# A change to a kernel

A Trainium2 kernel in Tile for eight cores. Each change is traced through the code before it is run; then its result is given, and at the end why.

## The inputs

From the reference program:

~~~python
kernel_name = 'mk_sandwich_d1_jaxref_r8_02f88b'
~~~

The reference program's inputs, by name, type and shape, before any split over the cores:

~~~text
L0_attn_x: bfloat16 [8, 512, 128]
L0_attn_W_in: bfloat16 [128, 128]
L0_attn_W_router: bfloat16 [4, 128]
L0_attn_W_kv: bfloat16 [256, 128]
L0_attn_W_beta: bfloat16 [128, 128]
L0_attn_b_beta: bfloat16 [4, 32]
L0_attn_W_q: bfloat16 [32, 128]
L0_attn_W_out: bfloat16 [128, 32]
L0_ffn_w1_w: bfloat16 [512, 128]
L0_ffn_w1_s: bfloat16 [512]
L0_ffn_w2_w: bfloat16 [512, 128]
L0_ffn_w2_s: bfloat16 [512]
L0_ffn_h1_w: bfloat16 [512, 512]
L0_ffn_h1_s: bfloat16 [512]
L0_ffn_h2_w: bfloat16 [512, 512]
L0_ffn_h2_s: bfloat16 [512]
L0_ffn_w3_w: bfloat16 [128, 512]
L0_ffn_w3_s: bfloat16 [128]
~~~

## The kernel

This version passes the check below.

~~~python
import numpy as np
import concourse.bass as bass
from concourse import mybir
from contextlib import ExitStack
dt = mybir.dt
A = mybir.AluOpType
F = mybir.ActivationFunctionType
AX = mybir.AxisListType.X
T = 512
NB = 4
NS = 32
WS = [96, 96, 96, 104, 120]
WO = [0, 96, 192, 288, 392]
NW = len(WS)
WM = max(WS)
G = 4
PC = 24
HD = 10
f32, f16, bf16 = dt.float32, dt.float16, dt.bfloat16
def input_shard_spec():
    return {"L0_attn_x": (("core_a", "core_b", "hbm"), None, None)}
def _const(nc, pool, name, arr):
    arr = np.ascontiguousarray(arr, dtype=np.float32)
    src = nc.inline_tensor(arr)
    t = pool.tile(list(arr.shape), f32, name=name)
    nc.gpsimd.dma_start(t[:], src[:])
    return t
def kernel(tc, ins, outs):
    nc = tc.nc
    x_in = ins["L0_attn_x"]
    g = lambda k: ins[k][:]
    V, S, PE, GP, SP = nc.vector, nc.scalar, nc.tensor, nc.gpsimd, nc.sync
    with ExitStack() as es:
        cst = es.enter_context(tc.sbuf_pool(name="cst", bufs=1))
        big = es.enter_context(tc.sbuf_pool(name="big", bufs=1))
        dram = es.enter_context(tc.tile_pool(name="dram", bufs=1, space=bass.MemoryType.DRAM))
        sps = es.enter_context(tc.psum_pool(name="sps", bufs=1))
        mps = es.enter_context(tc.psum_pool(name="mps", bufs=2))
        hps = es.enter_context(tc.psum_pool(name="hps", bufs=1))
        rps = [sps.tile([128, 512], f32, name=f"ps{k}")[:, 0:NS] for k in range(2)]
        def bank(dtype=f32, name="bank"):
            return mps.tile([128, 2048 // (4 if dtype == f32 else 2)], dtype, name=name)
        def pbank(dtype=f32):
            return bank(dtype, "pbank")
        p128 = np.arange(128)
        cc0 = 128
        misc = np.zeros((128, 128 + 120 + 122 + 1 + 16), np.float32)
        misc[:, 0:128] = np.eye(128)
        misc[:120, 128:248] = np.arange(120)[:, None] <= np.arange(120)[None, :]
        misc[:, 248:370] = np.arange(122)[None, :]
        misc[:, 370] = p128
        misc[:, 371:387] = (np.arange(4)[None, :] < np.arange(4)[:, None]).reshape(1, 16)
        miscf = _const(nc, cst, "miscf", misc)
        ident = miscf[:, 0:128]
        iotap = miscf[:, 370:371]
        trimask = miscf[:, 371:387]
        m16 = cst.tile([128, 370], f16, name="m16")
        V.tensor_copy(m16[:], miscf[:, 0:370])
        ident16 = m16[:, 0:128]
        tri16 = m16[:, 128:248]
        iota0 = m16[:, 248:370]
        identb = cst.tile([128, 128], bf16, name="identb")
        V.tensor_copy(identb[:], ident)
        Mt = [big.tile([128, WM // 2, 2, 128], f16, name=f"M{h}") for h in range(2)]
        hist = big.tile([128, WM + 1, NS], f16, name="hist")
        histT = big.tile([128, 128, NS], f16, name="histT")
        Slast = big.tile([128, NS], f16, name="Slast")
        xres = big.tile([WM, NW, 128], bf16, name="xres")
        woT = big.tile([128, 128], f32, name="woT")
        w1s = big.tile([128, 1, 512], bf16, name="w1s")
        w2s = big.tile([128, 1, 512], bf16, name="w2s")
        h1s = big.tile([128, 4, 512], bf16, name="h1s")
        h2s = big.tile([128, 4, 512], bf16, name="h2s")
        w3s = big.tile([128, 4, 128], f16, name="w3s")
        w3r = big.tile([128, 4, 128], bf16, name="w3r")
        s3b = big.tile([128, 128], bf16, name="s3b")
        scb = big.tile([128, 4, 4], bf16, name="scb")
        scf = big.tile([128, 4, 4], f32, name="scf")
        hs1 = big.tile([128, 4], f32, name="hs1")
        s12 = big.tile([128, 4], f32, name="s12")
        wkvT = big.tile([128, NB, 64], bf16, name="wkvT")
        wbT = big.tile([128, 128], bf16, name="wbT")
        bb = big.tile([128, 128], bf16, name="bb")
        qtok = big.tile([WM, NW, NS], f32, name="qtok")
        smh = big.tile([WM, NW, NB], f32, name="smh")
        act = big.tile([WM, NW, NB], f16, name="act")
        uw16 = big.tile([WM, NW, NB], f16, name="uw16")
        xtok = big.tile([WM, NW, 128], f16, name="xtok")
        mine = big.tile([WM, NW, 128], bf16, name="mine")
        halfm = big.tile([128, 4], f32, name="halfm")
        neghalf = big.tile([128, 4], f32, name="neghalf")
        V.memset(halfm[:], 0.5)
        V.memset(neghalf[:], -0.5)
        warm = big.tile([128, 1], f32, name="warm")
        GP.tensor_tensor(warm[:], halfm[:, 0:1], halfm[:, 0:1], op=A.pow)
        scrA = [dram.tile([NB, W, 2, NS], f16, name=f"scrA{w}") for w, W in enumerate(WS)]
        scrB = [dram.tile([NB, W, 2, NS], f16, name=f"scrB{w}") for w, W in enumerate(WS)]
        hd = [dram.tile([128, 128, NS], f16, name=f"hd{k}") for k in range(2)]
        sv = {}
        def rsqrt(pool, var, P, n, nm, eps=1e-5):
            v = pool.tile([128, n], f32, name=nm + "v")
            r = pool.tile([128, n], f32, name=nm + "r")
            GP.tensor_scalar(v[0:P], var, eps, None, op0=A.add)
            sv["pow"] = GP.tensor_tensor(r[0:P], v[0:P], neghalf[0:P, 0:n], op=A.pow)
            return r
        with tc.sbuf_pool(name="pro", bufs=1) as pro:
            xs = pro.tile([128, 4, 128], bf16, name="xs")
            SP.dma_start(out=xs[:], in_=x_in[0].rearrange("(c p) d -> p c d", p=128))
            wnat = pro.tile([128, 5, 128], bf16, name="wnat")
            S.dma_start(out=wnat[:, 0], in_=g("L0_attn_W_in")[:, :])
            S.dma_start(out=wnat[:, 1:3], in_=g("L0_attn_W_kv").rearrange("(a p) d -> p a d", p=128))
            S.dma_start(out=wnat[:, 3], in_=g("L0_attn_W_beta")[:, :])
            SP.dma_start(out=wnat[0:32, 4], in_=g("L0_attn_W_q")[:, :])
            SP.dma_start(out=wnat[32:36, 4], in_=g("L0_attn_W_router")[:, :])
            wout = pro.tile([128, 32], bf16, name="wout")
            SP.dma_start(out=wout[:], in_=g("L0_attn_W_out")[:, :])
            S.dma_start(out=bb[:], in_=g("L0_attn_b_beta").rearrange("n i -> (n i)").partition_broadcast(128))
            st = pro.tile([128, 4, 6], f32, name="st")
            mv = pro.tile([128, 4, 2], f32, name="mv")
            for c in range(4):
                V.bn_stats(st[:, c], xs[:, c])
                V.bn_aggr(mv[:, c], st[:, c])
            rstd = rsqrt(pro, mv[:, :, 1], 128, 4, "rx")
            with tc.issue_after(sv["pow"].ins):
                for h in range(2):
                    GP.memset(Mt[h][:].rearrange("p a b c -> p (a b c)").bitcast(f32), 0.0)
                GP.memset(hist[:], 0.0)
            xh = pro.tile([128, 4, 128], f32, name="xh")
            pxt = bank()
            for c in range(4):
                V.tensor_scalar(xh[:, c], xs[:, c], mv[:, c, 0:1], rstd[:, c : c + 1], op0=A.subtract, op1=A.mult)
                PE.transpose(pxt[:, c * 128 : (c + 1) * 128], xh[:, c], ident)
            xhT = pro.tile([128, 512], f32, name="xhT")
            S.copy(xhT[:], pxt[:])
            winT = pro.tile([128, 128], f32, name="winT")
            wrq = pro.tile([128, 36], f32, name="wrq")
            pwt = bank(bf16)
            for a in range(4):
                PE.transpose(pwt[:, a * 128 : (a + 1) * 128], wnat[:, a], identb[:])
            PE.transpose(pwt[:, 512:548], wnat[0:36, 4], identb[0:36, 0:36])
            V.tensor_copy(winT[:], pwt[:, 0:128])
            V.tensor_scalar(wrq[:], pwt[:, 512:548], 0.5, None, op0=A.mult)
            V.tensor_scalar(
                wkvT[:].rearrange("p n k -> p (n k)"), pwt[:, 128:384], 0.5, None, op0=A.mult
            )
            V.tensor_scalar(wbT[:], pwt[:, 384:512], 0.5, None, op0=A.mult)
            wo4 = pro.tile([128, 4, 32], bf16, name="wo4")
            V.tensor_copy(wo4[:], wout[:].unsqueeze(1).to_broadcast([128, 4, 32]))
            pwo = bank(bf16)
            PE.transpose(pwo[:, 0:128], wo4[:].rearrange("p a b -> p (a b)"), identb[:])
            V.tensor_copy(woT[:], pwo[:, 0:128])
            pxp = bank()
            PE.matmul(pxp[:], winT[:], xhT[:], start=True, stop=True)
            th0 = pro.tile([128, 512], f32, name="th0")
            S.activation(th0[:], pxp[:], F.Tanh, scale=0.5)
            xp = pro.tile([128, 560], f32, name="xp")
            V.memset(xp[:, 512:560], 0.0)
            V.scalar_tensor_tensor(xp[:, 0:512], th0[:], 1.0, pxp[:], op0=A.add, op1=A.mult)
            plq = bank()
            for w in range(NW):
                PE.matmul(
                    plq[0:WM, w * 36 : w * 36 + 36], xp[:, WO[w] : WO[w] + WM], wrq[:], start=True, stop=True
                )
            lq = plq[0:WM, 0 : NW * 36].rearrange("p (w c) -> p w c", c=36)
            lg = pro.tile([WM, NW, 4], f32, name="lg")
            V.tensor_copy(lg[:], lq[:, :, 32:36])
            S.copy(qtok[:], lq[:, :, 0:32])
            for w in range(NW):
                pxk = bank()
                PE.transpose(pxk[0:WM, 0:128], xp[:, WO[w] : WO[w] + WM], ident)
                S.copy(xtok[:, w], pxk[0:WM, 0:128])
            B4 = [WM, NW, 4]
            mx = pro.tile([WM, NW], f32, name="mx")
            V.tensor_reduce(mx[:], lg[:], axis=AX, op=A.max)
            sm = pro.tile(B4, f32, name="sm")
            V.tensor_tensor(sm[:], lg[:], mx[:].unsqueeze(2).to_broadcast(B4), op=A.subtract)
            S.activation(sm[:], sm[:], F.Exp)
            S.activation(warm[0:WM], sm[:, 0, 0:1], F.Gelu)
            sms = pro.tile([WM, NW], f32, name="sms")
            V.tensor_reduce(sms[:], sm[:], axis=AX, op=A.add)
            V.reciprocal(sms[:], sms[:])
            V.tensor_tensor(sm[:], sm[:], sms[:].unsqueeze(2).to_broadcast(B4), op=A.mult)
            V.tensor_scalar(smh[:], sm[:], 0.5, None, op0=A.mult)
            lgm = lg[:].unsqueeze(2).to_broadcast([WM, NW, 4, 4])
            lgn = lg[:].unsqueeze(3).to_broadcast([WM, NW, 4, 4])
            cmp = pro.tile([WM, NW, 4, 4], f32, name="cmp")
            eq = pro.tile([WM, NW, 4, 4], f32, name="eq")
            V.tensor_tensor(cmp[:], lgm, lgn, op=A.is_gt)
            V.tensor_tensor(eq[:], lgm, lgn, op=A.is_equal)
            eqf = eq[:].rearrange("p c n m -> p c (n m)")
            V.tensor_tensor(eqf, eqf, trimask[0:WM].unsqueeze(1).to_broadcast([WM, NW, 16]), op=A.mult)
            V.tensor_tensor(cmp[:], cmp[:], eq[:], op=A.add)
            rk = pro.tile(B4, f32, name="rk")
            V.tensor_reduce(rk[:], cmp[:], axis=AX, op=A.add)
            V.tensor_scalar(act[:], rk[:], 1.5, None, op0=A.is_lt)
            uw = pro.tile(B4, f32, name="uw")
            V.tensor_tensor(uw[:], sm[:], act[:], op=A.mult)
            V.tensor_reduce(sms[:], uw[:], axis=AX, op=A.add)
            V.tensor_scalar(sms[:], sms[:], 1e-8, None, op0=A.add)
            V.reciprocal(sms[:], sms[:])
            V.tensor_tensor(uw16[:], uw[:], sms[:].unsqueeze(2).to_broadcast(B4), op=A.mult)
        wk = es.enter_context(tc.sbuf_pool(name="wk", bufs=2))
        wk1 = es.enter_context(tc.sbuf_pool(name="wk1", bufs=1))
        rot = {
            nm: [wk1.tile([128, NS], f16, name=f"{nm}{k}") for k in range(4)] for nm in ("U", "dZ", "th", "ct")
        }
        pst = es.enter_context(tc.sbuf_pool(name="pst", bufs=1))
        es2 = es.enter_context(ExitStack())
        stp = es2.enter_context(tc.sbuf_pool(name="stp", bufs=2))
        V.memset(Slast[:], 0.0)
        win = {}
        def prep(w):
            W = WS[w]
            WG = W + 1
            d = {}
            win[w] = d
            pcb = pbank()
            pc = pcb[:, 480:484]
            PE.matmul(pc[0:W], tri16[0:W, 0:W], act[0:W, w], start=True, stop=True)
            for n in range(4):
                PE.matmul(
                    pcb[:, n * W : (n + 1) * W],
                    act[0:W, w, n : n + 1].to_broadcast([W, 128]),
                    tri16[0:W, 0:W],
                    start=True,
                    stop=True,
                )
            yield
            posA = wk.tile([WM, 4], f32, name="posA")
            V.tensor_tensor(posA[0:W], pc[0:W], act[0:W, w], op=A.mult)
            pcv = pcb[:, 0 : 4 * W].rearrange("p (n t) -> p n t", n=4)
            cm = wk.tile([1, 1], f32, name="cm")
            ci = wk.tile([1, 1], dt.int32, name="ci")
            V.tensor_reduce(cm[:], pcv[0:1, :, W - 1], axis=AX, op=A.max)
            Gm = wk.tile([WM, 4, WM + 2], f16, name="Gm")
            yield
            d["ci"] = ci
            V.tensor_copy(ci[:], cm[:])
            pos = wk.tile([128, 4 * WM], f16, name="pos", bufs=1)
            S.copy(pos[:, 0 : 4 * W], pcb[:, 0 : 4 * W])
            for n in range(4):
                V.tensor_scalar(
                    Gm[0:W, n, 0:WG], iota0[0:W, 0:WG], posA[0:W, n : n + 1], None, op0=A.is_equal
                )
                yield
            px = pbank()
            for n in range(4):
                PE.matmul(px[:, n * W : n * W + W], xtok[0:W, w], Gm[0:W, n, 1:WG], start=True, stop=True)
            pw = px[:, 480:488].rearrange("p (z n) -> p z n", z=2)
            for n in range(4):
                for z in range(2):
                    PE.matmul(
                        pw[0:W, z, n : n + 1],
                        Gm[0:W, n, 1 - z : 1 - z + W],
                        uw16[0:W, w, n : n + 1],
                        start=True,
                        stop=True,
                    )
            yield
            xc = wk.tile([128, 4 * WM], f16, name="xc")
            S.copy(xc[:, 0 : 2 * W], px[:, 0 : 2 * W])
            oh = wk.tile([128, 4, WM], f16, name="oh", bufs=3)
            d["oh"] = oh
            yield
            S.copy(xc[:, 2 * W : 4 * W], px[:, 2 * W : 4 * W])
            wc = wk.tile([WM, 2, 4], f32, name="wc")
            V.tensor_copy(wc[0:W], pw[0:W])
            yield
            xcn = lambda n: xc[:, n * W : n * W + W]
            pk = pbank()
            for n in range(4):
                PE.matmul(pk[0:W, n * 64 : n * 64 + 64], xcn(n), wkvT[:, n], start=True, stop=True)
            for n in range(4):
                PE.matmul(
                    pk[0:W, 256 + n * 32 : 288 + n * 32],
                    xcn(n),
                    wbT[:, n * 32 : n * 32 + 32],
                    start=True,
                    stop=True,
                )
            wb = wk.tile([WM, 2, 4, 32], f32, name="wb")
            V.tensor_copy(
                wb[0:W].rearrange("p z n i -> p (z n) i"),
                wc[0:W].rearrange("p z n -> p (z n)").unsqueeze(2).to_broadcast([W, 8, 32]),
            )
            yield
            kv = pk[0:W, 0:256].rearrange("p (n k j) -> p n k j", n=4, k=2)
            ksq = wk.tile([WM, 4, 32], f32, name="ksq")
            S.activation(ksq[0:W], kv[:, :, 0], F.Square)
            yield
            ss = wk.tile([WM, 4], f32, name="ss")
            V.tensor_reduce(ss[0:W], ksq[0:W], axis=AX, op=A.add)
            nrm = wk.tile([WM, 4], f32, name="nrm")
            GP.tensor_tensor(nrm[0:W], ss[0:W], halfm[0:W], op=A.pow)
            yield
            zb = wk.tile([WM, 128], f32, name="zb")
            V.tensor_tensor(zb[0:W], pk[0:W, 256:384], bb[0:W], op=A.add)
            yield
            tA = wk.tile([WM, 4, 2, 32], f16, name="tA")
            tB = wk.tile([WM, 4, 2, 32], f16, name="tB")
            S.activation(zb[0:W], zb[0:W], F.Tanh, scale=0.5)
            yield
            z4 = zb[0:W].rearrange("p (n i) -> p n i", n=4)
            V.tensor_scalar(zb[0:W], zb[0:W], 0.5, 0.5, op0=A.mult, op1=A.add)
            S.mul(tB[0:W, :, 0], kv[:, :, 1], -1.0)
            yield
            V.tensor_tensor(tA[0:W, :, 0], z4, wb[0:W, 1], op=A.mult)
            yield
            V.tensor_tensor(tA[0:W, :, 1], z4, tA[0:W, :, 0], op=A.subtract)
            SP.dma_start(
                out=scrA[w][:].rearrange("n p q i -> p n (q i)"), in_=tA[0:W].rearrange("p n q i -> p n (q i)")
            )
            yield
            V.tensor_scalar(nrm[0:W], nrm[0:W], 1e-6, None, op0=A.add)
            yield
            V.reciprocal(nrm[0:W], nrm[0:W])
            yield
            kn = wk.tile([WM, 4, 32], f16, name="kn")
            V.tensor_tensor(kn[0:W], kv[:, :, 0], nrm[0:W].unsqueeze(2).to_broadcast([W, 4, 32]), op=A.mult)
            yield
            S.copy(tB[0:W, :, 1], kn[0:W])
            SP.dma_start(
                out=scrB[w][:].rearrange("n p q i -> p n (q i)"), in_=tB[0:W].rearrange("p n q i -> p n (q i)")
            )
            ptk = pbank(f16)
            PE.transpose(ptk[:, 0:W], kn[0:W].rearrange("p n i -> p (n i)"), ident16[0:W, 0:W])
            ptw = pbank()
            PE.transpose(ptw[:, 0:W], wb[0:W, 0].rearrange("p n i -> p (n i)"), ident[0:W, 0:W])
            yield
            kncol = wk.tile([128, WM], f16, name="kncol")
            wkcol = wk.tile([128, WM], f16, name="wkcol")
            okcol = wk.tile([128, WM], f16, name="okcol")
            wcol = wk.tile([128, WM], f32, name="wcol")
            omw = wk.tile([128, WM], f32, name="omw")
            S.mul(kncol[:, 0:W], ptk[:, 0:W], -1.0)
            S.copy(wcol[:, 0:W], ptw[:, 0:W])
            yield
            V.memset(wkcol[:, 0:1], 0.0)
            V.tensor_tensor(wkcol[:, 1:W], kncol[:, 1:W], wcol[:, 0 : W - 1], op=A.mult)
            GP.tensor_tensor(okcol[:, 0:W], kncol[:, 0:W], wkcol[:, 0:W], op=A.subtract)
            GP.tensor_scalar(omw[:, 0:W], wcol[:, 0:W], -1.0, 1.0, op0=A.mult, op1=A.add)
            d.update(kncol=kncol, wkcol=wkcol, okcol=okcol, wcol=wcol, omw=omw)
            d["bcb"] = wk.tile([128, WM, 2, NS], f16, name="bcb")
            d["KV"] = wk.tile([128, WM, NS], f16, name="KV")
            d["mc"] = {}
            d["ready"] = True
            yield
            for n in range(4):
                V.tensor_scalar(oh[:, n, 0:W], pos[:, n * W : n * W + W], iotap, None, op0=A.is_equal)
                yield
        def fetch(w, a, b):
            d = win[w]
            L = b - a
            stg = stp.tile([128, PC, 2, NS], f16, name="stg", bufs=5)
            d["stg", a] = stg
            for dst, src in ((stg[:, 0:L], scrB[w]), (d["bcb"][:, a:b], scrA[w])):
                for n in range(4):
                    SP.dma_start(
                        out=dst[32 * n : 32 * n + 32].rearrange("p t q i -> p (t q i)"),
                        in_=src[n, a:b].rearrange("t q i -> (t q i)").partition_broadcast(32),
                    )
        def build(w, a, b):
            d = win[w]
            L = b - a
            stg = d["stg", a]
            mc = stp.tile([128, PC, 2, NS], f16, name="mc")
            d["mc"][a] = mc
            h = (L + 1) // 2
            for lo, hi in ((0, h), (h, L)):
                cb = lambda c: c[:, a + lo : a + hi].unsqueeze(2).to_broadcast([128, hi - lo, NS])
                GP.tensor_tensor(d["KV"][:, a + lo : a + hi], stg[:, lo:hi, 0], cb(d["kncol"]), op=A.mult)
                yield
                GP.tensor_tensor(mc[:, lo:hi, 1], stg[:, lo:hi, 1], cb(d["wkcol"]), op=A.mult)
                yield from idle(2)
                GP.tensor_tensor(mc[:, lo:hi, 0], stg[:, lo:hi, 1], cb(d["okcol"]), op=A.mult)
                yield from idle(2)
        def build0(b):
            d = win[0]
            stg = d["stg", 0]
            V.tensor_tensor(
                d["KV"][:, 0:b], stg[:, 0:b, 0], d["kncol"][:, 0:b].unsqueeze(2).to_broadcast([128, b, NS]), op=A.mult
            )
            for E, z, c in ((V, 0, "okcol"), (GP, 1, "wkcol")):
                for n in range(4):
                    sl = slice(32 * n, 32 * n + 32)
                    E.tensor_tensor(
                        Mt[0][sl, 0:b, z, sl],
                        stg[sl, 0:b, 1],
                        d[c][sl, 0:b].unsqueeze(2).to_broadcast([32, b, NS]),
                        op=A.mult,
                    )
        def idle(n):
            for _ in range(n):
                yield
        def spread(w, a, b):
            H = WS[w] // 2
            h = 0 if a < H else 1
            mc = win[w]["mc"][a]
            for n in range(4):
                sl = slice(32 * n, 32 * n + 32)
                SP.dma_start(out=Mt[h][sl, a - h * H : b - h * H, :, sl], in_=mc[sl, 0 : b - a])
        def pieces(w, half):
            W = WS[w]
            lo, hi = (0, W // 2) if half == 0 else (W // 2, W)
            return [(a, min(a + PC, hi)) for a in range(lo, hi, PC)]
        def step(w, s, last):
            d = win[w]
            W = WS[w]
            H = W // 2
            M = Mt[0][:, s] if s < H else Mt[1][:, s - H]
            bcb = d["bcb"]
            prev = sv["S1"]
            pt = rps[s % 2]
            U, dZ, th, ct = (rot[nm][s % 4][:] for nm in ("U", "dZ", "th", "ct"))
            PE.matmul(pt, ident16, d["KV"][:, s], start=True, stop=False)
            if s == 0:
                dZ0 = rot["dZ"][3][:]
                V.tensor_tensor(dZ0, prev, bcb[:, 0, 1], op=A.mult)
                PE.matmul(pt, M[:, 0], prev, start=False, stop=False)
                PE.matmul(pt, ident16, dZ0, start=False, stop=True)
            else:
                PE.matmul(pt, M[:, 0], sv["S2"], start=False, stop=False)
                PE.matmul(pt, ident16, sv["dZ"], start=False, stop=False)
                PE.matmul(pt, M[:, 1], sv["th"], start=False, stop=False)
                PE.matmul(pt, ident16, sv["ct"], start=False, stop=True)
            if s < W - 1:
                V.tensor_tensor(dZ, prev, bcb[:, s + 1, 1], op=A.mult)
            S.activation(th, pt, F.Tanh)
            S.activation(U, prev, F.Copy, scale=d["omw"][:, s : s + 1])
            if s < W - 1:
                V.tensor_tensor(ct, th, bcb[:, s + 1, 0], op=A.mult)
            if s == 0:
                S.copy(hist[:, 0], prev)
            dst = hist[:, s + 1]
            V.scalar_tensor_tensor(dst, th, d["wcol"][:, s : s + 1], U, op0=A.mult, op1=A.add)
            if last:
                V.scalar_tensor_tensor(Slast[:], th, d["wcol"][:, s : s + 1], U, op0=A.mult, op1=A.add)
            sv.update(S2=prev, S1=dst, th=th, dZ=dZ, ct=ct)
        def flush(w, a, b):
            SP.dma_start(out=hd[w % 2][a:b].rearrange("q p i -> p q i"), in_=hist[:, a:b])
        def layernorm(src, dst, P, nm):
            st_ = wk.tile([128, 6], f32, name="lnst")
            mv_ = wk.tile([128, 2], f32, name="lnmv")
            nb_ = wk.tile([128, 1], f32, name="lnnb")
            V.bn_stats(st_[0:P], src)
            yield
            V.bn_aggr(mv_[0:P], st_[0:P])
            r_ = rsqrt(wk, mv_[0:P, 1:2], P, 1, "ln")
            GP.tensor_tensor(nb_[0:P], mv_[0:P, 0:1], r_[0:P], op=A.mult)
            GP.tensor_scalar(nb_[0:P], nb_[0:P], -1.0, None, op0=A.mult)
            yield
            yield
            S.activation(dst, src, F.Identity, scale=r_[0:P], bias=nb_[0:P])
        def hload(w, a, b):
            SP.dma_start(out=histT[a:b], in_=hd[w % 2][a:b])
        def post(w):
            W = WS[w]
            oh = win[w]["oh"]
            prod = [pst.tile([WM, NS // 2, NB, NS], f16, name=f"prod{k}") for k in range(2)]
            hf = histT[0 : W + 1].rearrange("p (n j) i -> p n j i", n=4)
            sq = bank()[:, 0:128]
            def gather(j0):
                ph = hps.tile([128, 4, NB, NS], f32, name="ph", bufs=2)
                for n in range(4):
                    PE.matmul(
                        ph[0:W, :, n], oh[0 : W + 1, n, 0:W], hf[:, n, j0 : j0 + 4], start=True, stop=True
                    )
                return ph
            def accum(q):
                PE.matmul(
                    sq[0:W],
                    ident16[0:W, 0:W],
                    prod[(q % 8) // 4][0:W, q // 8 * 4 + q % 4].rearrange("p n i -> p (n i)"),
                    start=(q == 0),
                    stop=(q == 31),
                )
            if w == 0:
                ffn_scales()
            pa = gather(0)
            yield
            for j0 in range(0, 32, 8):
                pb = gather(j0 + 4)
                for q in range(5):
                    if q < 4:
                        j = j0 + q
                        V.tensor_scalar(
                            prod[0][0:W, j0 // 2 + q], pa[0:W, q], qtok[0:W, w, j : j + 1], None, op0=A.mult
                        )
                    elif j0 < 24:
                        pa = gather(j0 + 8)
                    yield
                    if q < 4:
                        accum(j0 + q)
                    if q > 0:
                        accum(j0 + 3 + q)
                    if q < 4:
                        j = j0 + 4 + q
                        S.activation(
                            prod[1][0:W, j0 // 2 + q], pb[0:W, q], F.Copy, scale=qtok[0:W, w, j : j + 1]
                        )
            yield
            sg = wk.tile([WM, 128], f32, name="sg")
            s2 = wk.tile([WM, 128], f32, name="s2")
            S.activation(s2[0:W], sq[0:W], F.Square)
            s2v = s2[0:W].rearrange("p (n i) -> p n i", n=4)
            GP.tensor_tensor(s2v, s2v, smh[0:W, w].unsqueeze(2).to_broadcast([W, 4, 32]), op=A.mult)
            yield
            S.activation(sg[0:W], sq[0:W], F.Tanh, scale=0.5)
            yield from idle(2)
            V.scalar_tensor_tensor(sg[0:W], sg[0:W], 1.0, s2[0:W], op0=A.add, op1=A.mult)
            yield
            po = bank()
            PE.transpose(po[:, 0:W], sg[0:W], ident[0:W, 0:W])
            oT = wk.tile([128, WM], f32, name="oT")
            S.copy(oT[:, 0:W], po[:, 0:W])
            yield
            py = bank()
            PE.matmul(py[0:W, 0:128], oT[:, 0:W], woT[:], start=True, stop=True)
            yield
            x1 = wk.tile([WM, 128], f32, name="x1")
            yield from layernorm(py[0:W, 0:128], x1[0:W], W, "a")
            GP.tensor_tensor(x1[0:W], x1[0:W], xres[0:W, w], op=A.add)
            yield from idle(2)
            xh2 = wk.tile([WM, 128], f16, name="xh2")
            yield from layernorm(x1[0:W], xh2[0:W], W, "b")
            yield
            pz = bank(f16)
            PE.transpose(pz[:, 0:W], xh2[0:W], ident16[0:W, 0:W])
            z = wk.tile([128, WM], f16, name="z")
            S.copy(z[:, 0:W], pz[:, 0:W])
            yield
            p1, p2 = bank(), bank()
            sl_ = wk.tile([128, 4 * WM], f32, name="sl_")
            ha = wk.tile([128, 4 * WM], f16, name="ha")
            rr = [slice(m * W, (m + 1) * W) for m in range(4)]
            for wt, pp in ((w1s, p1), (w2s, p2)):
                for m in range(4):
                    PE.matmul(pp[:, rr[m]], wt[:, 0, m * 128 : (m + 1) * 128], z[:, 0:W], start=True, stop=True)
                yield
                for m in (2, 3) if wt is w2s else (0, 1):
                    S.activation(sl_[:, rr[m]], p1[:, rr[m]], F.Tanh, scale=hs1[:, m : m + 1])
            for m in (0, 2):
                r = slice(m * W, (m + 2) * W)
                V.scalar_tensor_tensor(sl_[:, r], sl_[:, r], 1.0, p1[:, r], op0=A.add, op1=A.mult)
                yield
            for m in range(4):
                V.scalar_tensor_tensor(
                    ha[:, rr[m]], sl_[:, rr[m]], s12[:, m : m + 1], p2[:, rr[m]], op0=A.mult, op1=A.mult
                )
                yield
            for wt, si in ((h1s, 2), (h2s, 3)):
                hb = wk.tile([128, 4 * WM], f16, name="hb")
                pp = bank()
                for m in range(4):
                    for kk in range(4):
                        PE.matmul(
                            pp[:, rr[m]],
                            wt[:, kk, m * 128 : (m + 1) * 128],
                            ha[:, rr[kk]],
                            start=(kk == 0),
                            stop=(kk == 3),
                        )
                    yield
                    if m % 2:
                        for q in (m - 1, m):
                            S.activation(hb[:, rr[q]], pp[:, rr[q]], F.Gelu, scale=scf[:, si, q : q + 1])
                ha = hb
            yield
            pf = bank()
            for kk in range(4):
                PE.matmul(
                    pf[0:W, 0:128], ha[:, kk * W : (kk + 1) * W], w3s[:, kk], start=(kk == 0), stop=(kk == 3)
                )
            yield
            o1 = wk.tile([WM, 128], f32, name="o1")
            yield from layernorm(pf[0:W, 0:128], o1[0:W], W, "c")
            GP.tensor_tensor(mine[0:W, w], o1[0:W], x1[0:W], op=A.add)
        def ffn_weights():
            for nm, t_ in (("w1", w1s), ("w2", w2s), ("h1", h1s), ("h2", h2s), ("w3", w3r)):
                SP.dma_start_transpose(out=t_[:], in_=g(f"L0_ffn_{nm}_w")[:, :])
            for k, nm in enumerate(("w1", "w2", "h1", "h2")):
                GP.dma_start(out=scb[:, k], in_=g(f"L0_ffn_{nm}_s").rearrange("(m p) -> p m", p=128))
            GP.dma_start(out=s3b[:], in_=g("L0_ffn_w3_s").partition_broadcast(128))
        def ffn_scales():
            GP.tensor_copy(scf[:], scb[:])
            GP.tensor_scalar(hs1[:], scf[:, 0], 0.5, None, op0=A.mult)
            GP.tensor_tensor(s12[:], hs1[:], scf[:, 1], op=A.mult)
            for q in range(4):
                GP.tensor_tensor(w3s[:, q], w3r[:, q], s3b[:], op=A.mult)
        for w in range(NW):
            SP.dma_start(out=xres[0 : WS[w], w], in_=x_in[0, WO[w] : WO[w] + WS[w]])
        V.memset(mine[:].rearrange("p w d -> p (w d)"), 0.0)
        V.memset(histT[:].rearrange("p q i -> p (q i)"), 0.0)
        def run(*gens):
            for g_ in gens:
                for _ in g_:
                    pass
        def loads(w):
            for p in pieces(w, 1):
                yield from build(w, *p)
                spread(w, *p)
            while w + 1 < NW and not win.get(w + 1, {}).get("ready"):
                yield
            if w + 1 < NW:
                for p in pieces(w + 1, 0) + pieces(w + 1, 1):
                    fetch(w + 1, *p)
                yield from idle(7)
                for p in pieces(w + 1, 0):
                    yield from build(w + 1, *p)
            if w == 0:
                ffn_weights()
        run(prep(0))
        first = [(0, 8), (8, 24), (24, 48)]
        for p in first + pieces(0, 1):
            fetch(0, *p)
        build0(8)
        for p in first[1:]:
            run(build(0, *p))
            spread(0, *p)
        for k in range(2):
            SP.dma_start(out=hd[k][:], in_=histT[:])
        ET = mybir.EngineType
        ms = es.enter_context(ExitStack())
        ms.enter_context(tc.manual_schedule(engines={ET.PE, ET.Activation, ET.DVE, ET.SP, ET.Pool}))
        sv.update(S1=Slast[:])
        posts = []
        for w in range(NW):
            W = WS[w]
            H = W // 2
            ld = loads(w)
            pr = prep(w + 1) if w + 1 < NW else iter(())
            for s in range(H):
                if s == H - 1:
                    run(pr, ld)
                step(w, s, s == H - 1)
                if s % 8 == 7:
                    flush(w, s - 7, s + 1)
                next(ld, None)
                next(pr, 0)
                for k, g_ in enumerate(list(posts)):
                    if k < len(posts) - 1 or s >= HD:
                        if next(g_, 0) is not None:
                            posts.remove(g_)
                if s == H - 6:
                    cnt = nc.values_load(win[w]["ci"][0:1, 0:1], min_val=0, max_val=W)
            if w + 1 < NW:
                for p in pieces(w + 1, 0):
                    spread(w + 1, *p)
            lo = H - H % 8
            flush(w, lo, H + 1)
            hload(w, 0, H + 1)
            with ExitStack() as nest:
                for s0 in range(H, W, G):
                    nest.enter_context(tc.If(cnt > s0))
                    for s in range(s0, s0 + G):
                        step(w, s, s == s0 + G - 1)
            sv.update(S1=Slast[:], S2=None)
            flush(w, H + 1, W + 1)
            hload(w, H + 1, W + 1)
            if w + 1 < NW:
                posts.append(post(w))
        run(*posts)
        ms.close()
        run(post(NW - 1))
        es2.close()
        evp = es.enter_context(tc.sbuf_pool(name="evp", bufs=1))
        every = evp.tile([WM, 8, NW, 128], bf16, name="every")
        with tc.collective(replica_groups=[list(range(8))], shared_outs=[every[:]], sems=1) as cc:
            (recv,) = cc.sems
            cc.remote_dma_broadcast_einops(
                every[:].rearrange("p r w d -> p r (w d)"),
                mine[:].rearrange("p w d -> p (w d)"),
                remote_sem=recv,
                repeat="R p f -> S p R f",
            )
            cc.wait_inc(recv, 16, acquire=[every[:]])
        for w in range(NW):
            (SP if w % 2 else S).dma_start(
                out=outs[0][:, WO[w] : WO[w] + WS[w]].rearrange("b p d -> p b d"), in_=every[0 : WS[w], :, w]
            )
~~~

## The check

Each version is built for the chip and then run in the instruction-level simulator with its race detector on. The run must end, and the outputs must be finite and agree with the reference within bounds. A version can fail by a data race, a semaphore race, a deadlock, NaN or inf, wrong values, a read of memory that it has not written, or a refusal by the build. The simulator fills memory that was never written with NaN and refuses most reads of bytes that still belong to an earlier tile. Tile gives a tile its slot at its first write; tiles of one tag take their slots in the order in which the code first writes them, while other ready work may be reordered; a deadlock over slots is found when the kernel is built. The race detector takes semaphore waits and drains, with what follows from them, as order. Queue order serves between TensorE's matmuls and transposes, except in the row-tile case below; on another engine it does not order a compute instruction's write after an earlier compute instruction's read, whatever the distance. It also counts as data races, when nothing orders them, two engines on one PSUM bank and 32-partition quadrant, reads included; two matmuls from different row tiles of one tiling mode into one bank and quadrant; and two Pool instructions in which different Q7 cores both read or both write the same 16 partitions, the cores being counted from each operand's start partition. A wait on an engine's compute instruction covers its earlier compute instructions. Most reads of SBUF or PSUM bytes last written under another tensor's name are refused, padding included.

## Change 1, to the kernel above

~~~diff
--- before.py
+++ after.py
@@ -15,7 +15,7 @@
 WM = max(WS)
 G = 4
 PC = 24
-HD = 10
+HD = 12
 f32, f16, bf16 = dt.float32, dt.float16, dt.bfloat16
 def input_shard_spec():
     return {"L0_attn_x": (("core_a", "core_b", "hbm"), None, None)}
@@ -348,21 +348,31 @@
             for n in range(4):
                 V.tensor_scalar(oh[:, n, 0:W], pos[:, n * W : n * W + W], iotap, None, op0=A.is_equal)
                 yield
-        def fetch(w, a, b):
+        def fetchb(w, a, b, eng=(SP, SP)):
+            for n in range(4):
+                eng[n % 2].dma_start(
+                    out=win[w]["bcb"][32 * n : 32 * n + 32, a:b].rearrange("p t q i -> p (t q i)"),
+                    in_=scrA[w][n, a:b].rearrange("t q i -> (t q i)").partition_broadcast(32),
+                )
+        def fetch(w, a, b, eng=(SP, SP)):
             d = win[w]
-            L = b - a
-            stg = stp.tile([128, PC, 2, NS], f16, name="stg", bufs=5)
-            d["stg", a] = stg
-            for dst, src in ((stg[:, 0:L], scrB[w]), (d["bcb"][:, a:b], scrA[w])):
-                for n in range(4):
-                    SP.dma_start(
-                        out=dst[32 * n : 32 * n + 32].rearrange("p t q i -> p (t q i)"),
-                        in_=src[n, a:b].rearrange("t q i -> (t q i)").partition_broadcast(32),
-                    )
+            H = WS[w] // 2
+            half = int(a >= H)
+            if ("stg", half) not in d:
+                d["stg", half] = stp.tile([128, WM // 2, 2, NS], f16, name="stg")
+            for n in range(4):
+                eng[n % 2].dma_start(
+                    out=d["stg", half][32 * n : 32 * n + 32, a - half * H : b - half * H].rearrange(
+                        "p t q i -> p (t q i)"
+                    ),
+                    in_=scrB[w][n, a:b].rearrange("t q i -> (t q i)").partition_broadcast(32),
+                )
         def build(w, a, b):
             d = win[w]
             L = b - a
-            stg = d["stg", a]
+            H = WS[w] // 2
+            half = int(a >= H)
+            stg = d["stg", half][:, a - half * H : b - half * H]
             mc = stp.tile([128, PC, 2, NS], f16, name="mc")
             d["mc"][a] = mc
             h = (L + 1) // 2
@@ -596,27 +606,32 @@
                 for _ in g_:
                     pass
         def loads(w):
+            if w == 1:
+                ffn_weights()
             for p in pieces(w, 1):
                 yield from build(w, *p)
                 spread(w, *p)
             while w + 1 < NW and not win.get(w + 1, {}).get("ready"):
                 yield
             if w + 1 < NW:
-                for p in pieces(w + 1, 0) + pieces(w + 1, 1):
-                    fetch(w + 1, *p)
-                yield from idle(7)
+                W1 = WS[w + 1]
+                fetch(w + 1, 0, W1 // 2)
+                fetchb(w + 1, 0, W1)
+                yield from idle(5)
                 for p in pieces(w + 1, 0):
                     yield from build(w + 1, *p)
-            if w == 0:
-                ffn_weights()
+                fetch(w + 1, W1 // 2, W1)
         run(prep(0))
         first = [(0, 8), (8, 24), (24, 48)]
-        for p in first + pieces(0, 1):
-            fetch(0, *p)
+        for p in first:
+            fetch(0, *p, eng=(SP, S))
+            fetchb(0, p[0], p[1], eng=(SP, S))
         build0(8)
         for p in first[1:]:
             run(build(0, *p))
             spread(0, *p)
+        fetch(0, 48, 96)
+        fetchb(0, 48, 96)
         for k in range(2):
             SP.dma_start(out=hd[k][:], in_=histT[:])
         ET = mybir.EngineType
@@ -636,11 +651,11 @@
                 if s % 8 == 7:
                     flush(w, s - 7, s + 1)
                 next(ld, None)
-                next(pr, 0)
-                for k, g_ in enumerate(list(posts)):
-                    if k < len(posts) - 1 or s >= HD:
-                        if next(g_, 0) is not None:
-                            posts.remove(g_)
+                slots = 2 - int(next(pr, 0) is None)
+                ready = posts if s >= HD else posts[:-1]
+                for g_ in list(ready[:slots]):
+                    if next(g_, 0) is not None:
+                        posts.remove(g_)
                 if s == H - 6:
                     cnt = nc.values_load(win[w]["ci"][0:1, 0:1], min_val=0, max_val=W)
             if w + 1 < NW:
~~~

### Trace

1. The hunks, in order.
 - `HD` 10 → 12: the step at which the newest post may advance.
 - `fetchb`: loads `bcb` from `scrA`, two queues possible.
 - `fetch`: loads `scrB` into a half-window tile, tag `stg`, `[128, 60, 2, 32]` f16, default bufs 2 instead of 5; key `("stg", half)`.
 - `build`: slices that tile.
 - `loads`: `ffn_weights` moves to the start of `loads(1)`; first-half fetch, full `bcb` fetch, idle 5 instead of 7, second-half fetch last.
 - Prologue: first loads split over SP and S; the half 48..96 is fetched after the builds.
 - Step loop: a budget `slots` is shared by `pr` and `posts`, instead of one advance per eligible post. This moves uses of tag `bank` (`mps`, bufs 2).

2. `stg` space: 2 × 60·2·32·2 = 15,360 bytes, against 5 × 24·2·32·2 = 15,360. There is no growth.

3. Indices. For w=3, H=52, pieces are (0,24),(24,48),(48,52) and (52,76),(76,100),(100,104). The last slices 48:52 of half 1. For w=4 half 1 ends at 60, which fits. `build0` reads `d["stg", 0]`, which is half 0, covered for 0..8 by the first fetch. All bytes read are fetched first.

4. Does a `stg` slot get taken before its readers are issued? Tile (1,0) is first written at s=23 of window 0 and takes the slot of (0,0), whose last reader is the prologue build of (24,48). Tile (1,1) is fetched after the builds of (1,0) and takes the slot of (0,1), read by the builds of s=0..19. The same alternation holds later; this closes.

5. `mc` has two slots and three pieces per half for w+1=3 and 4, with the `spread` after the loop. In window 2, `prep` reaches `d["ready"] = True` on its 23rd call (s=22). `loads` fetches at s=23, idles until s=27, builds piece 0 at 28..37 and piece 1 at 38..47. Piece 2 therefore comes only inside `run(pr, ld)` at s=47. Pool's third `mc` waits for SP's spread, and SP needs only `flush(2, 40, 48)`, whose hist columns come from steps up to 46, plus the new fetch, whose slot waits on earlier Pool builds. No cycle arises. Window 3: half 1 takes s=0..29, idle 30..34, pieces at 35..44 and 45.., and the third again in `run` at s=51. This closes.

6. `ffn_weights` is traced at w=1, s=0. `ffn_scales` is traced by the first call of post(0), at w=1, s=12. The writes of `scb`, `w3r`, `s3b` precede the reads in code and Tile adds the waits. All DMA transposes are on SP, one stream. DMA from S is the HWDGE path and is legal for the plain loads.

7. Calls in one post. One after `gather(0)`, 20 in the j0 loop (21), then 22; `smh` product 23; tanh and idle 24, 25; 26 after the multiply-add; `oT` 27; `py` 28; layernorm a 29–31; idle 32, 33; layernorm b 34–36; 37; `pz`/`z` 38. Call 39 writes p1, call 40 runs tanh on p1 blocks 0, 1 and then writes p2, call 41 runs tanh on blocks 2, 3. p1 is read until call 42, p2 until 46. h1/h2 take 47–54, then 55, `pf` 56, layernorm c 57–59, end at 60. The last `gather` is at call 17. `sq` is first written by `accum(0)` in call 2 and last read by tanh in call 24.

8. Calls in `prep`: 27 yields, so `next(pr, 0) is None` for s=0..26 and slots=1; from s=27 slots=2. In window 4 `pr` is `iter(())`, so slots=2 throughout.

9. Schedule of posts by hand.
 - Window 1: P0 gets s=12..47, 36 calls.
 - Window 2: P0 gets 12 calls for s<12 (48), then the only slot at s=12..23 (60, removed). P1 gets s=24..47, 24 calls.
 - Window 3 (H=52): P1 gets s=0..26 (51). From s=27 both advance; P1 ends at s=35, P2 gets s=27..51, 25 calls.
 - Window 4 (H=60): P2 gets s=0..11 (37). From s=12 P2 and P3 both advance.

10. Does `hload(w, ...)` overwrite `histT` before the gathers of post(w-1) are traced? The counts at the ends of windows 1, 2, 3, 4 are 36, 24, 25, 48, all at least 17. This closes.

11. Do two posts need more than two `bank` tiles at once? PSUM holds ps0, ps1, two `bank`, two `pbank`, two `ph`: eight banks, so `bank` has exactly two slots.
 Window 3: at s=27 P1 makes call 52, inside h2, with one `pp`. P2's `sq` takes the other slot. `pf` at call 56 follows the gelus that free `pp`. Two suffice.
 Window 4: at s=12, P2 makes call 38 (`pz`, read by the copy to `z`) and P3 call 1. At s=13, P2's call 39 writes p1, then P3's call 2 writes `sq` through `accum(0)`. Both slots are now held. At s=14, P2's call 40 issues `PE.matmul(pp[:, rr[m]], ...)` into p2, which needs a third slot.

12. Can either slot be freed first? `sq` is read last by P3's call 24, at s=35, and its later accumulations are behind the p2 matmul on PE. p1 is read by `S.activation(sl_[:, rr[m]], p1[:, rr[m]], ...)` for m=2, 3 in call 41, at s=15. That activation is behind `S.activation(th, pt, F.Tanh)` of step 15 on the S queue. That tanh needs step 15's matmuls, which are behind the p2 matmul on PE. `tc.manual_schedule` names PE, Activation and DVE, so code order is kept on them; the skill pages also give ScalarE as strict FIFO and matmuls as in program order. The cycle is p2 matmul → p1 release → S tanh → PE step 15 → p2 matmul.

13. Did the old schedule avoid this? There each eligible post got its own call: P2 had 42 calls after window 3, and 52 when P3 started at s=10 of window 4. p1/p2 never met a live `sq`. The shared budget is what delays P2 into the overlap, by a margin of many calls, so a count off by one or two does not change it.

14. Forecast: the `stg` rework, the weights move and the `histT` reuse close. The slot cycle on `bank` in window 4 is certain in the fixed order and is met while the kernel is built, before any simulated value. A deadlock is expected.

Verdict before the run: it deadlocks (chance of passing: 4 in 100).

### Result

The version deadlocked.

~~~text
concourse.bass_interp.DeadlockException: Deadlock detected!
Tile bank_6007 (needed by I-6054, InstMatmult from kernel.py::480) is waiting for a slot of tag 'bank' (without tag= or offset=, a tile's tag is its name) of pool 'mps' (bufs=2); all of that tag's slots are held by bank_6024, bank_6025.
If the tiles on a line above must be live at the same time, raise bufs= for their tag or give some of them another tag.
Core 0, ins I-6057, InstMatmult from kernel.py::425 deadlocked waiting for instruction I-6054, InstMatmult from kernel.py::480 to start in instruction I-6057
Core 0, ins I-6058, InstMatmult from kernel.py::432 deadlocked waiting for instruction I-6057, InstMatmult from kernel.py::425 to start in instruction I-6058
Core 0, ins I-6059, InstMatmult from kernel.py::433 deadlocked waiting for instruction I-6058, InstMatmult from kernel.py::432 to start in instruction I-6059
Core 0, ins I-6060, InstMatmult from kernel.py::434 deadlocked waiting for instruction I-6059, InstMatmult from kernel.py::433 to start in instruction I-6060
Core 0, ins I-6061, InstMatmult from kernel.py::435 deadlocked waiting for instruction I-6060, InstMatmult from kernel.py::434 to start in instruction I-6061
Core 0, ins I-6063, InstActivation from kernel.py::438 deadlocked waiting for instruction I-6061, InstMatmult from kernel.py::435 to complete in instruction I-6063
Core 0, ins I-6064, InstActivation from kernel.py::439 deadlocked waiting for instruction I-6063, InstActivation from kernel.py::438 to start in instruction I-6064
Core 0, ins I-6065, InstTensorTensor from kernel.py::441 deadlocked waiting for instruction I-6063, InstActivation from kernel.py::438 to complete in instruction I-6065
Core 0, ins I-6066, InstTensorScalarPtr from kernel.py::445 deadlocked waiting for instruction I-6063, InstActivation from kernel.py::438 to complete in instruction I-6066
Core 0, ins I-6066, InstTensorScalarPtr from kernel.py::445 deadlocked waiting for instruct
~~~

## Trying a fix

Steps 9 to 12 found this overlap in window 4. Line 480 is `accum`: P3's `sq`, bank_6007, needs a slot at s=14, while P2's `p1` and `p2`, bank_6024 and bank_6025, hold both. I-6057 to I-6063 are step 15. P3 must start after `p2` is read.

~~~diff
--- before.py
+++ after.py
@@ -16,5 +16,5 @@
 G = 4
 PC = 24
-HD = 12
+HD = [12, 12, 12, 12, 24]
 f32, f16, bf16 = dt.float32, dt.float16, dt.bfloat16
 def input_shard_spec():
@@ -653,5 +653,5 @@
                 next(ld, None)
                 slots = 2 - int(next(pr, 0) is None)
-                ready = posts if s >= HD else posts[:-1]
+                ready = posts if s >= HD[w] else posts[:-1]
                 for g_ in list(ready[:slots]):
                     if next(g_, 0) is not None:
~~~

In window 4 P2 passes call 46, the last read of `p2`, at s=21. P3 starts at s=24 and writes `sq` at s=26, beside one `pp` of P2. It still gets 36 calls before `hload`, above the 17 its gathers need, the same count as P0 in window 1. Earlier windows are unchanged. The remaining risk is a race in the reworked fetches that the build deadlock hid. Chance of passing: 85 in 100.

The patched version passed the check.

The patched version passed, though it was not run on a chip. The patch cures the fault and keeps the shared budget. It gives up `post(3)` beside `post(2)` for s=12..23 of window 4, more than needed. "P3 must start after `p2` is read" is too strong: starting at s=14 puts `accum(0)` at s=16, after call 42, the last read of `p1`. A gate tied to that call would outlast a changed schedule. P2's call 46 falls at s=20, not s=21: it has 25 calls after window 3 and makes one per step.

## Why change 1 failed

The rule that decides the case, from the stated slot behaviour and the message, is that a tile takes its slot at its first write. `sq` is created in call 1 of `post(3)`, but `accum(0)` first writes it in call 3, behind p2's first write, so `sq` is the tile refused. The last reads of p1, in calls 41 and 42, are behind the tanh of step 15 or need what follows it on ScalarE, and that tanh needs matmuls queued on PE behind the refused one, so no slot can come free. In the passing kernel every eligible post advanced: `post(2)` had 42 calls after window 3 and 52 by s=10 of window 4, past p1 and p2 before `post(3)` began.

On a chip. The build stops while the instructions are being ordered, so no program exists and nothing reaches a chip.

The trace in hindsight. The forecast of a deadlock was right; steps 8 and 9 decided it, with the call budget and the counts that bring about the meeting of p1, p2 and `sq` in window 4.

Step 7 is false in "`sq` is first written by `accum(0)` in call 2": call 2 yields after `prod[0]`, and call 3 runs `accum(0)`. Step 11 is false in "P3's call 2 writes `sq`", "Both slots are now held" and the claim that p2 "needs a third slot": p2 gets the second slot at s=14, and `sq` is refused later in that step. Step 12 is false in "The cycle is p2 matmul → p1 release": the waiter is the `sq` matmul. Step 13 is false in "a count off by one or two does not change it": two calls further on, `post(2)` would issue call 42 at s=14 before `accum(0)`, and p1's slot would come free for `sq`.

The failing build left the doubts over `stg`, `mc` and `histT` open. The patched version keeps those hunks and passed, so the check found no fault in them as they stand together.

To carry over. When a change alters how often interleaved generators advance under a manual schedule, tabulate each one's call count per window. Then count the tiles of each tag live at once from their first write to their last use, placing each first write on the right side of its `yield`. Where the count exceeds `bufs`, ask whether the last use that frees a slot depends on the write that waits for it or on anything queued behind that write; if this holds for every slot, it is a deadlock.
